# A change to a kernel

A Trainium2 kernel in raw Bass. Each change is traced through the code before it is run; then its result is given, and at the end why.

## The inputs

The reference program's inputs, by name, type and shape:

~~~text
L0_attn_x: float32 [4, 512, 128]
L0_attn_g1: float32 [128]
L0_attn_b1: float32 [128]
L0_attn_Wqkv_a: float32 [128, 384]
L0_attn_bqkv_a: float32 [384]
L0_attn_Wp_a: float32 [128, 128]
L0_attn_bp_a: float32 [128]
L0_attn_Wqkv_s: float32 [128, 384]
L0_attn_bqkv_s: float32 [384]
L0_attn_Wo_s: float32 [128, 128]
L0_attn_bo_s: float32 [128]
L0_attn_Wo: float32 [128, 128]
L0_attn_bo: float32 [128]
L0_attn_gm: float32 [128]
L0_attn_bm: float32 [128]
L0_attn_W1: float32 [128, 512]
L0_attn_b1m: float32 [512]
L0_attn_W2: float32 [512, 128]
L0_attn_b2m: float32 [128]
L0_ffn_attn_norm_w: float32 [128]
L0_ffn_ffn_norm_w: float32 [128]
L0_ffn_qkv_w: float32 [128, 1536]
L0_ffn_qkv_b: float32 [1536]
L0_ffn_proj_w: float32 [1024, 128]
L0_ffn_proj_b: float32 [128]
L0_ffn_attn_sink: float32 [16]
L0_ffn_gate_w: float32 [128, 32]
L0_ffn_gate_b: float32 [32]
L0_ffn_W_up: float32 [32, 128, 256]
L0_ffn_W_down: float32 [32, 128, 128]
~~~

## The kernel

This version passes the check below. Parts that the changes do not touch are left out, as marked.

~~~python
from contextlib import ExitStack
import concourse.bass as bass
from concourse import mybir
F32 = mybir.dt.float32
BF16 = mybir.dt.bfloat16
F16 = mybir.dt.float16
I32 = mybir.dt.int32
U32 = mybir.dt.uint32
ALU = mybir.AluOpType
ACT = mybir.ActivationFunctionType
AX = mybir.AxisListType
P = 128
D = 128
NB, SEQ = 4, 512
BPS = SEQ // P
NBLK = NB * BPS
EPS = 1e-5
HEADS, KVH, DH = 16, 4, 64
# ... lines 19 to 21 left out
PAIRS = HEADS // 2
NE, TOPK, DFF = 32, 4, 128
TILES = NBLK * TOPK + NE
AH, AE = 16, 8
AW = AE + 1
GATHERS = 16
# ... lines 28 to 57 left out
    def link(ins):
        count[0] += 1
        ins.then_inc(sem, 1)
        eng.wait_ge(sem, count[0])
    link.count = count
    return link
def setup(nc, g, w, S):
    with ExitStack() as ctx:
        def sb(name, shape, dt=F32):
            return ctx.enter_context(nc.sbuf_tensor("setup_" + name, shape, dt))
        qkb = sb("qk_bias", [NCH, 2, P])
        narrow = sb("bias_narrow", [16, 4, AE])
        wide = sb("bias_wide", [16, P])
# ... lines 71 to 78 left out
        def halves(t):
            half = KVH * DH
# ... lines 81 to 87 left out
        for dst, at in halves(g.w_qk):
# ... lines 89 to 95 left out
        for dst, at in ((g.w_proj[0:DH, 0:4, :], 0), (g.w_proj[DH:P, 0:4, :], 256),
                        (g.w_proj[0:DH, 4:8, :], 512), (g.w_proj[DH:P, 4:8, :], 768)):
# ... lines 98 to 105 left out
        for kind, (name, at) in enumerate((("L0_attn_bqkv_a", 0), ("L0_attn_bqkv_a", D), ("L0_attn_bqkv_s", 0), ("L0_attn_bqkv_s", D))):
# ... lines 107 to 121 left out
        last = []
        for half in range(2):
# ... lines 124 to 184 left out
                    dve.tensor_scalar(g.dup_bias[:, 17 + at:21 + at], g.dup_bias[:, at:at + 4], g.c.f("cols")[:, sign:sign + 1],
                                      None, ALU.mult)
# ... lines 187 to 198 left out
def residual(pool, g, plus, sem):
    u, wide = g.u[:, :, :], [P, NBLK, D]
    pool.tensor_tensor(u, g.x[:, :, :], g.stat.mean[:, :].unsqueeze(2).broadcast_to(wide), ALU.subtract).then_inc(sem, 1)
    pool.wait_ge(sem, 1)
    pool.tensor_tensor(u, u, g.stat.r[:, :].unsqueeze(2).broadcast_to(wide), ALU.mult).then_inc(sem, 1)
    pool.wait_ge(sem, 2)
    pool.tensor_tensor(u, u, plus.unsqueeze(1).broadcast_to(wide), ALU.add).then_inc(sem, 1)
def normalise(nc, g, S, tag, src):
    st = g.stat
    with ExitStack():
        roots, v_ready, rooted = S(f"{tag}_norm_chain"), S(f"{tag}_norm_var"), S(f"{tag}_norm_sqrt")
        with nc.Block() as block:
            @block.vector
            def _(dve):
                link = chained(dve, roots)
                for i in range(NBLK):
                    last = dve.bn_stats(st.six[:, i, :], src[:, i, :])
                link(last)
                for i in range(NBLK):
                    last = dve.bn_aggr(st.mv[:, i, :], st.six[:, i, :])
                link(last)
                link(dve.tensor_copy(st.mean[:, :], st.mv[:, :, 0]))
                link(dve.tensor_scalar(st.v[:, :], st.mv[:, :, 1], EPS, None, ALU.add))
                def rsqrt(y, v, n):
                    dve.wait_ge(rooted, n)
                    link(dve.reciprocal(y, st.s[:, :]))
                    link(dve.tensor_tensor(st.t[:, :], y, y, ALU.mult))
                    link(dve.tensor_tensor(st.t[:, :], st.t[:, :], v, ALU.mult))
                    link(dve.tensor_scalar(st.t[:, :], st.t[:, :], -0.5, 1.5, ALU.mult, ALU.add))
                    link(dve.tensor_tensor(y, y, st.t[:, :], ALU.mult))
                rsqrt(st.r[:, :], st.v[:, :], 1)
                link(dve.tensor_tensor(st.v2[:, :], st.r[:, :], st.r[:, :], ALU.mult))
                link(dve.tensor_tensor(st.v2[:, :], st.v2[:, :], st.mv[:, :, 1], ALU.mult))
                link(dve.tensor_scalar(st.v2[:, :], st.v2[:, :], EPS, None, ALU.add))
                rsqrt(st.rr[:, :], st.v2[:, :], 2)
                link(dve.tensor_tensor(st.rr[:, :], st.rr[:, :], st.r[:, :], ALU.mult))
            @block.scalar
            def _(act):
                act.wait_ge(roots, 4)
                act.activation(st.s[:, :], st.v[:, :], ACT.Sqrt).then_inc(rooted, 1)
                act.wait_ge(roots, 12)
                act.activation(st.s[:, :], st.v2[:, :], ACT.Sqrt).then_inc(rooted, 1)
def sink_attention(nc, g, S, tag):
    with ExitStack() as ctx:
        def sb(name, shape, dt=F32):
            return ctx.enter_context(nc.sbuf_tensor(f"{tag}_{name}", shape, dt))
        hn = sb("hn", [P, BPS, D])
        hT = sb("hT", [P, SEQ])
        qT = sb("qT", [P, QCH, SEQ])
        kz = sb("kz", [P, KVH, SEQ])
# ... lines 249 to 267 left out
        NP = BPS * PAIRS
# ... lines 269 to 273 left out
        normed, hT_turned, hT_ready = S(tag + "_normed"), S(tag + "_hT_turned"), S(tag + "_hT")
# ... lines 275 to 280 left out
        y_turned, yT_ready, projected, added = S(tag + "_y_turned"), S(tag + "_yT"), S(tag + "_proj"), S(tag + "_added")
        chain, ones, zeroed = S(tag + "_chain"), S(tag + "_ones"), S(tag + "_zeroed")
        centred, u_made = S(tag + "_centred"), S(tag + "_u_made")
        qk_banks = (scores[0:2], turned)
        v_banks = (scores[2], av[0])
        NEXT_NORM, NEXT_TURN, TAIL_TURN, TAIL_PROJECT = 1, 4, 2, 4
# ... lines 287 to 289 left out
        with nc.Block() as block:
            @block.vector
            def _(dve):
                dve.memset(v[:, :, :, DH:VW], 1.0).then_inc(ones, 1)
                def rows_norm(b):
                    blks = bass.DynSlice(b * BPS, BPS)
# ... lines 296 to 300 left out
                def add_proj(b, blk):
# ... lines 302 to 304 left out
                    at = g.u[:, bass.DynSlice(b * BPS + blk, 1), :].rearrange("p o d -> p (o d)")
# ... lines 306 to 329 left out
                def pairs(b, last):
                    n_link = [0]
                    def link(ins):
                        n_link[0] += 1
                        ins.then_inc(chain, 1)
                        dve.wait_ge(chain, b * CHAIN + n_link[0])
                    def row_max(n):
                        blk, pr = divmod(n, PAIRS)
                        k, half = divmod(pr, 2)
                        dve.wait_ge(scored, b * NP + n + 1)
                        w = keys(blk)
                        at = neg[:, blk, 4 * k + half:4 * k + 4:2]
# ... lines 342 to 407 left out
            def _(act):
# ... lines 409 to 420 left out
                def pairs(b, last):
                    def exps(n):
                        blk, pr = divmod(n, PAIRS)
                        k, half = divmod(pr, 2)
# ... lines 425 to 433 left out
                        if half:
                            act.wait_ge(sink_sum, b * NP // 2 + n // 2 + 1)
                            at = sinks[:, blk, 4 * k:4 * k + 4]
# ... lines 437 to 467 left out
            def _(pe):
# ... lines 469 to 515 left out
                def pairs(b, is_last):
                    def score(n):
                        blk, pr = divmod(n, PAIRS)
                        k, half = divmod(pr, 2)
# ... lines 520 to 532 left out
                    def turn(n):
# ... lines 534 to 538 left out
                        for h in range(2):
                            for j in range(nk):
                                at = (h * nk + j) * P
                                last = pe.transpose(turned[n % 2][:, at:at + P], probs[:, n % 2, h, j * P:(j + 1) * P], ident)
                        last.then_inc(p_turned, 1)
                    def mix(n):
                        blk, pr = divmod(n, PAIRS)
                        k, half = divmod(pr, 2)
# ... lines 547 to 554 left out
                        for h in range(2):
                            q = 2 * h + half
                            for j in range(nk):
                                at = (slice(None), blk - nk + 1 + j, kv, slice(None))
# ... lines 559 to 590 left out
def route(nc, g, S, tag):
    c, r = g.c, g.routing
    with ExitStack() as ctx:
        def sb(name, shape, dt=F32):
            return ctx.enter_context(nc.sbuf_tensor(f"{tag}_{name}", shape, dt))
        hn = sb("rms_rows", [P, NBLK, D])
# ... lines 597 to 600 left out
        at = sb("top_at_f", [P, NBLK, 8])
# ... lines 602 to 610 left out
        work = sb("work", [P, NBLK, NE])
# ... lines 612 to 627 left out
        chain, squared, rooted = S(tag + "_r_chain"), S(tag + "_r_squared"), S(tag + "_r_sqrt")
# ... lines 629 to 633 left out
        with nc.Block() as block:
# ... lines 635 to 664 left out
            def _(pe):
# ... lines 666 to 677 left out
                flat = any16[:, :, :].rearrange("p i e -> p (i e)")
# ... lines 679 to 690 left out
            def _(dve):
# ... lines 692 to 721 left out
                dve.tensor_tensor(e4[:, :, :], top[:, :, 0:TOPK], top[:, :, 0:1].broadcast_to([P, NBLK, TOPK]), ALU.subtract).then_inc(exped, 1)
# ... lines 723 to 738 left out
                flat = lambda t: t[:, :, :].rearrange("p e i -> p (e i)")
# ... lines 740 to 754 left out
                link(dve.tensor_scalar(le[:, :], tile_end[:, :], c.f("cols")[:, 0:1], None, ALU.is_le))
# ... lines 756 to 778 left out
                dve.wait_ge(mapped, NBLK * TOPK)
                dve.tensor_copy(r.token[:, :], g.bank[7][:, 0:TILES])
def experts(nc, g, S, tag, before):
    c, r = g.c, g.routing
    U = GATHERS
# ... lines 784 to 787 left out
    with ExitStack() as ctx:
        def sb(name, shape, dt=F32):
            return ctx.enter_context(nc.sbuf_tensor(f"{tag}_{name}", shape, dt))
        idx = sb("tile_tokens", [P, U], U32)
        fence = sb("tile_fence", [1, 1])
        rows = sb("tile_rows", [P, U, D])
# ... lines 794 to 799 left out
        idx_ready = S(tag + "_e_idx")
        gathered = [S(f"{tag}_e_gathered{j}") for j in range(U)]
        stored = [S(f"{tag}_e_stored{j}") for j in range(YR)]
        x_turned, x_ready, upped, silued = (S(tag + "_e_" + n) for n in ("x_turned", "x", "upped", "silu"))
# ... lines 804 to 812 left out
        with nc.Block() as block:
            @block.gpsimd
            def _(pool):
                def gathers(t, first):
                    for q in range(U // 4):
# ... lines 818 to 820 left out
                        pool.tensor_copy(idx[:, 4 * q:4 * q + 4], r.token[:, bass.DynSlice(t * U + 4 * q, 4)]).then_inc(idx_ready, 1)
                        if not first:
                            pool.wait_ge(x_turned, t * U - U + 4 * q + 4)
                        pool.wait_ge(idx_ready, t * (U // 2) + 2 * q + 2)
                        pool.tensor_tensor(fence[:, :], fence[:, :], fence[:, :], ALU.add).then_inc(idx_ready, 1)
                        for j in range(4 * q, 4 * q + 4):
                            pool.indirect_dma_start(out=rows[:, j, :], out_offset=None, in_=g.rows_dram,
                                                    in_offset=bass.IndirectOffsetOnAxis(ap=idx[:, j:j + 1], axis=0)).then_inc(gathered[j], 16)
                pool.memset(fence[:, :], 0.0).then_inc(idx_ready, 1)
# ... lines 830 to 833 left out
            def _(pe):
# ... lines 835 to 841 left out
                def step(s, r8, q, on, n):
# ... lines 843 to 851 left out
                    if on(0):
                        pe.wait_ge(gathered[r8], q * 16 + 16 + gathered_before[r8])
                        if not (isinstance(s, int) and s < 2):
                            pe.wait_ge(x_ready, s - 1)
                        pe.transpose(b_rows[r8 % 2][:, 0:P], rows[:, r8, :], c.ident).then_inc(x_turned, 1)
                    if on(1):
                        pe.wait_ge(x_ready, s)
# ... lines 859 to 877 left out
            def _(act):
                def step(s, r8, q, on, *_):
                    if on(0):
                        act.wait_ge(x_turned, s + 1)
                        if not (isinstance(s, int) and s < 2):
                            act.wait_ge(upped, s - 1)
                        act.activation(rowsT[:, r8 % 2, :], b_rows[r8 % 2][:, 0:P], ACT.Copy, scale=c.col("ffn_w")).then_inc(x_ready, 1)
                    if on(1):
                        act.wait_ge(upped, s)
                        if not (isinstance(s, int) and s < 3):
# ... lines 888 to 891 left out
            def _(dve):
                def step(s, r8, q, on, *_):
                    if on(3):
                        dve.wait_ge(a_turned, s - 2)
                        if not (isinstance(s, int) and s < 5):
                            dve.wait_ge(downed, s - 4)
                        dve.tensor_copy(actT[:, (r8 - 3) % 2, :], b_act[(r8 - 3) % 2][:, 0:P]).then_inc(a_ready, 1)
                    if on(1):
                        dve.wait_ge(silued, s)
                        if not (isinstance(s, int) and s < 5):
# ... lines 902 to 904 left out
                    if on(4):
                        dve.wait_ge(downed, s - 3)
                        if not (isinstance(s, int) and s - 4 < YR):
# ... lines 908 to 911 left out
            def _(sp):
                with sp.Fori(0, TILES // YR) as t:
                    for j in range(YR):
                        sp.wait_ge(y_ready, t * YR + j + 1)
                        sp.dma_start(g.y_dram[bass.DynSlice((t * YR + j) * P, P), :], y[:, j, :]).then_inc(stored[j], 16)
                for j in range(YR):
                    sp.wait_ge(stored[j], TILES // YR * 16)
def combine(nc, g, S, tag, before):
    r = g.routing
    with ExitStack() as ctx:
        def sb(name, shape, dt=F32):
            return ctx.enter_context(nc.sbuf_tensor(f"{tag}_{name}", shape, dt))
        BLKS = COMBINED
        N = BLKS * TOPK
        gathers = TILES // GATHERS
        fetched_before = (gathers + before * (gathers + NBLK // BLKS)) * 16
        idx = sb("c_slots", [P, N], U32)
        fence = sb("c_fence", [1, 1])
        rows = sb("c_rows", [P, N, D])
        weight = sb("c_weight", [P, N])
        idx_ready, added, started = (S(tag + "_c_" + n) for n in ("idx", "added", "started"))
        fetched = [S(f"{tag}_e_gathered{j}") for j in range(N)]
        with nc.Block() as block:
            @block.gpsimd
            def _(pool):
                def turn(t, first):
                    for q in range(BLKS):
                        if not first:
                            pool.wait_ge(added, t * N - N + TOPK * (q + 1))
                        pool.tensor_copy(idx[:, TOPK * q:TOPK * (q + 1)], r.slot[:, bass.DynSlice(t * N + TOPK * q, TOPK)]).then_inc(idx_ready, 1)
                        pool.wait_ge(idx_ready, t * 2 * BLKS + 2 * q + 2)
                        pool.tensor_tensor(fence[:, :], fence[:, :], fence[:, :], ALU.add).then_inc(idx_ready, 1)
                        for j in range(TOPK * q, TOPK * (q + 1)):
                            pool.indirect_dma_start(out=rows[:, j, :], out_offset=None, in_=g.y_dram,
                                                    in_offset=bass.IndirectOffsetOnAxis(ap=idx[:, j:j + 1], axis=0)).then_inc(fetched[j], 16)
                pool.memset(fence[:, :], 0.0).then_inc(idx_ready, 1)
                turn(0, True)
                with pool.Fori(1, NBLK // BLKS) as t:
                    turn(t, False)
            @block.vector
            def _(dve):
                dve.scalar_tensor_tensor(g.x[:, :, :].rearrange("p i d -> p (i d)"), g.u[:, :, :].rearrange("p i d -> p (i d)"), 0.5,
                                         g.x[:, :, :].rearrange("p i d -> p (i d)"), ALU.mult, ALU.add).then_inc(started, 1)
                dve.wait_ge(started, 1)
                with dve.Fori(0, NBLK // BLKS) as t:
                    for j in range(N):
                        dve.wait_ge(fetched[j], t * 16 + 16 + fetched_before)
                        at = g.x[:, bass.DynSlice(t * BLKS + j // TOPK, 1), :].rearrange("p o d -> p (o d)")
                        dve.scalar_tensor_tensor(at, rows[:, j, :], r.weight[:, bass.DynSlice(t * N + j, 1)], at, ALU.mult, ALU.add).then_inc(added, 1)
                        dve.wait_ge(added, t * N + j + 1)
def window_and_linear(nc, g, S):
# ... lines 963 to 968 stand in the diff
        xT = sb("xT", [P, SEQ])
        dup = sb("dup", [P, 4, NCK, SEQ], F16)
        own_a = sb("own_a", [P, 4, NCK, SEQ], F16)
        R = 3
        whole = sb("whole", [P, R, SEQ])
        high = sb("high", [P, R, SEQ], F16)
# ... lines 975 to 983 stand in the diff
        state = sb("state", [P, BPS - 1, AH * AW])
        probs = sb("probs", [P, 2, 2, 2 * P])
        va_high = sb("va_high", [P, BPS, AH, AW], F16)
        va_low = sb("va_low", [P, BPS, AH, AW], F16)
        p_high = sb("p_high", [P, 3, 4, P], F16)
        p_low = sb("p_low", [P, 3, 4, P], F16)
        fence = sb("fence", [P, 2])
# ... lines 991 to 1001 left out
        NP, NQ, NZ, NS = BPS * PAIRS, BPS * 4, 17, 16
        ones, normed, x_turned, x_ready = (S("l_" + n) for n in ("ones", "normed", "x_turned", "x"))
        z_made, z_copied, z_used, q_made = (S("l_" + n) for n in ("z_made", "z_copied", "z_used", "q_made"))
        high_made, dup_v, dup_p, fenced = (S("l_" + n) for n in ("high", "dup_v", "dup_p", "fenced"))
        va_rounded, va_parted, centred = (S("l_" + n) for n in ("va_rounded", "va_parted", "centred"))
        t_made, t_biased, k_exped, t_ready = (S("l_" + n) for n in ("t_made", "t_biased", "k_exped", "t_ready"))
# ... lines 1008 to 1010 left out
        l_scored, l_masked, l_mixed, l_out, w_out = (S("l_" + n) for n in ("l_scored", "l_masked", "l_mixed", "l_out", "w_out"))
        y_turned, yT_ready, m_made, m_ready, projected, added = (
            S("l_" + n) for n in ("y_turned", "yT", "m_made", "m", "projected", "added"))
        chain = S("l_chain")
# ... lines 1015 to 1021 stand in the diff
            if k in BY_DVE:
                eng.wait_ge(dup_v, b * len(BY_DVE) + n)
            else:
                eng.wait_ge(dup_p, b * (NS - len(BY_DVE)) + k + 1 - n)
        def low_rows(kind):
            return c.f("cols")[:, 1:2] if kind in (QA, QS) else c.f("cols")[:, 2:3]
# ... lines 1028 to 1033 left out
            j, up = pr % 4, pr // 4
            return j, 2 * up, (8 * up + j, 8 * up + 4 + j)
        with nc.Block() as block:
            @block.vector
# ... lines 1038 to 1050 stand in the diff
                    bank = tbank[blk]
                    for k, dst in ((1, va), (2, vs)):
                        dve.tensor_tensor(dst[:, blk, :, 0:AE], bank[:, k * D:(k + 1) * D].rearrange("p (h e) -> p h e", e=AE),
                                          g.row[:, a + k * D:a + (k + 1) * D].rearrange("p (h e) -> p h e", e=AE), ALU.add)
                    dve.tensor_tensor(kz[:, blk, :], bank[:, 0:D], g.row[:, a:a + D], ALU.add).then_inc(t_biased, 1)
                def token_keys(b, blk):
                    dve.wait_ge(k_exped, b * BPS + blk + 1)
# ... lines 1058 to 1067 stand in the diff
                def products(b, tail):
                    for k in range(NZ):
                        if k >= 2 * NCK:
                            dve.wait_ge(z_copied, b * NZ + k + 1)
# ... lines 1072 to 1075 left out
                            if k < NS:
                                wait_split(dve, b, k - R)
                            dst = whole[:, k % R, :] if k < NS else qcT[:, :]
                            dve.scalar_tensor_tensor(dst, raised[:, i, :], 1.0, floor[:, i, :], ALU.min, ALU.add).then_inc(q_made, 1)
                        if k - 1 in BY_DVE:
                            dve.wait_ge(high_made, b * NS + k)
# ... lines 1082 to 1089 left out
                        if k == 13:
                            dve.wait_ge(va_rounded, b + 1)
                            dve.tensor_tensor(va_low[:, :, :, :], va[:, :, :, :], va_high[:, :, :, :], ALU.subtract).then_inc(va_parted, 1)
                    dve.wait_ge(st_made, b + 1)
                    dve.tensor_tensor(state[:, :, :], misc[:, 0:(BPS - 1) * AH * AW].rearrange("p (m n) -> p m n", n=AH * AW),
                                      c.f("blockdiag").unsqueeze(1).broadcast_to([P, BPS - 1, AH * AW]), ALU.mult).then_inc(st_ready, 1)
                def pairs(b, last):
                    n_link = [0]
                    def link(ins):
                        n_link[0] += 1
                        ins.then_inc(chain, 1)
                        dve.wait_ge(chain, b * CHAIN + n_link[0])
# ... lines 1102 to 1107 left out
                    def part_probs(n):
                        m = 2 * keys(n // PAIRS)
                        dve.wait_ge(p_rounded, b * NP + n + 1)
                        dve.tensor_tensor(p_low[:, n % 3, 0:m // P, :], turned[n % 2][:, 0:m].rearrange("p (j q) -> p j q", q=P),
                                          p_high[:, n % 3, 0:m // P, :], ALU.subtract).then_inc(p_parted, 1)
                    def causal(m):
# ... lines 1114 to 1116 left out
                        dve.tensor_tensor(linT[:, m % 2], lin_bank[:, :].rearrange("p (h q) -> p h q", q=P),
                                          c.f("causal_t").unsqueeze(1).broadcast_to([P, 4, P]), ALU.mult).then_inc(l_masked, 1)
                    def outs(blk):
# ... lines 1120 to 1124 left out
                        link(dve.reciprocal(den[:, 0, :], a[:, :, AE]))
                        dve.tensor_tensor(yy[:, i, 0, :].rearrange("p (h e) -> p h e", e=AE), a[:, :, 0:AE],
                                          den[:, 0, :].unsqueeze(2).broadcast_to([P, AH, AE]), ALU.mult).then_inc(w_out, 1)
# ... lines 1128 to 1130 left out
                        link(dve.reciprocal(den[:, 1, :], den[:, 1, :]))
                        dve.tensor_tensor(yy[:, i, 1, :].rearrange("p (h e) -> p h e", e=AE), a[:, :, 0:AE],
                                          den[:, 1, :].unsqueeze(2).broadcast_to([P, AH, AE]), ALU.mult).then_inc(l_out, 1)
                    row_max(0)
                    for n in range(NP + 2):
# ... lines 1136 to 1138 left out
                            part_probs(n - 1)
                        if n < NP and n % 2 == 0:
                            causal(n // 2)
                        if n >= PAIRS + 1 and (n - PAIRS - 1) % PAIRS == 0:
# ... lines 1143 to 1151 stand in the diff
                    pairs(b, False)
                    products(b + 1, b)
                pairs(NB - 1, True)
                add_proj(NB - 1, BPS - 1)
            @block.sync
            def _(sp):
                sp.wait_ge(zeroed, 1)
                def place(b):
                    for k in (2 * NCK - 2, 2 * NCK - 1):
                        wait_split(sp, b, k)
                    for j in range(4):
                        rows = slice(32 * j, 32 * j + 32)
                        sp.dma_start(own_a[rows, j, :, :], dup[rows, KA, :, :]).then_inc(placed, 16)
# ... lines 1165 to 1168 left out
            def _(pool):
                pool.memset(own_a[:, :, :, :], 0.0).then_inc(zeroed, 1)
                pool.memset(fence[:, :], 0.0).then_inc(fenced, 1)
                pool.wait_ge(fenced, 1)
                def splits(b, before):
                    mine = [k for k in range(NS) if k not in BY_DVE]
                    for i, k in enumerate(mine):
                        if i:
                            pool.wait_ge(dup_p, b * len(mine) + i)
                        elif before:
                            pool.wait_ge(dup_p, b * len(mine))
                        if k < 2 * NCK:
                            pool.wait_ge(z_copied, b * NZ + k + 1)
                        else:
# ... lines 1183 to 1194 stand in the diff
                def copy_y(b, blk):
                    act.wait_ge(y_turned, b * BPS + blk + 1)
                    act.activation(yT[:, :, :], misc[:, 0:2 * P].rearrange("p (j q) -> p j q", q=P), ACT.Copy).then_inc(yT_ready, 1)
                def copy_m(b, blk):
                    act.wait_ge(m_made, b * BPS + blk + 1)
                    act.activation(mT[:, :], misc[:, 0:P], ACT.Identity, bias=c.col("bp_a")).then_inc(m_ready, 1)
                def products(b, tail):
                    for k in range(NZ):
# ... lines 1203 to 1210 left out
                        else:
                            if k >= 10:
                                act.wait_ge(q_made, b * 9 + k - 10 + 1)
                            act.activation(raised[:, k % 2, :], zbank[k % 4][:, :], ACT.Exp, bias=bias).then_inc(z_copied, 1)
# ... lines 1215 to 1221 left out
                        if k == 3 and tail is not None:
                            copy_m(tail, BPS - 1)
                        if 6 <= k < 6 + BPS:
                            blk = k - 6
# ... lines 1226 to 1232 stand in the diff
                    def exps(n):
                        blk, pr = divmod(n, PAIRS)
                        act.wait_ge(maxed, b * NP + n + 1)
                        if n >= 2:
                            act.wait_ge(p_turned, b * NP + n - 1)
                        w = keys(blk)
                        for h in range(2):
                            last = act.activation(probs[:, n % 2, h, 0:w], scores[n % 2][:, h * w:(h + 1) * w], ACT.Exp,
# ... lines 1241 to 1250 left out
                    for n in range(NP + 1):
                        if n < NP:
                            exps(n)
                        if n >= 1:
                            round_probs(n - 1)
                        m = n - PAIRS - 3
                        if n < NP and m >= 0 and m % PAIRS == 0:
# ... lines 1258 to 1265 stand in the diff
                    pairs(b, False)
                    products(b + 1, b)
                pairs(NB - 1, True)
                copy_y(NB - 1, BPS - 1)
                copy_m(NB - 1, BPS - 1)
            @block.tensor
            def _(pe):
                pe.wait_ge(ones, 2)
                def turn_rows(b):
                    pe.wait_ge(normed, b + 1)
                    for j in range(BPS):
                        last = pe.transpose(misc[:, j * P:(j + 1) * P], hn[:, j, :], c.ident)
                    last.then_inc(x_turned, 1)
                def turn_y(b, blk):
                    pe.wait_ge(l_out, b * BPS + blk + 1)
                    if blk:
                        pe.wait_ge(added, b * BPS + blk)
# ... lines 1283 to 1292 left out
                def products(b, tail):
                    pe.wait_ge(x_ready, b + 1)
                    for k in range(NZ):
# ... lines 1296 to 1304 left out
                        lhs = g.w_dup[:, kind, ck * P:(ck + 1) * P] if k < NS else g.w_qs[:, :]
                        pe.matmul(zbank[k % 4][:, :], lhs, xT[:, :], start=True, stop=True).then_inc(z_made, 1)
                        if tail is not None:
# ... lines 1308 to 1313 left out
                            if k == 6:
                                pe.wait_ge(added, tail * BPS + BPS)
# ... lines 1316 to 1318 left out
                    pe.wait_ge(t_ready, b * BPS + BPS)
                    for m in range(BPS - 1):
                        for j in range(m + 1):
                            last = pe.matmul(misc[:, m * AH * AW:(m + 1) * AH * AW], ktok[:, j, :],
                                             vs[:, j].rearrange("p h e -> p (h e)"), start=j == 0, stop=j == m)
                    last.then_inc(st_made, 1)
                def pairs(b, is_last):
# ... lines 1326 to 1337 left out
                    def turn(n):
# ... lines 1339 to 1343 left out
                        for h in range(2):
                            for j in range(nk):
                                at = (h * nk + j) * P
                                last = pe.transpose(turned[n % 2][:, at:at + P], probs[:, n % 2, h, j * P:(j + 1) * P], c.ident)
                        last.then_inc(p_turned, 1)
                    def mix(n):
# ... lines 1350 to 1356 left out
                        for h, head in enumerate(pair_heads(pr)[2]):
                            for j in range(nk):
                                at = (slice(None), blk - nk + 1 + j, head, slice(None))
                                for i, (p, vv) in enumerate(((p_high, va_low), (p_low, va_high), (p_high, va_high))):
                                    last = pe.matmul(win_out[:, head * AW:(head + 1) * AW], p[:, n % 3, h * nk + j, :], vv[at],
                                                     start=j == 0 and i == 0, stop=j == nk - 1 and i == 2)
                        last.then_inc(mixed, 1)
                    def lin_score(m):
# ... lines 1365 to 1367 left out
                        else:
                            wait_split(pe, b, NS - 1)
                        rows = slice(32 * j, 32 * j + 32)
                        cols = slice(blk * P, (blk + 1) * P)
                        for ck in range(4):
                            last = pe.matmul(lin_bank[:, ck * P:(ck + 1) * P], dup[rows, KS, ck, cols], dup[rows, QS, ck, cols],
# ... lines 1374 to 1390 left out
                    for n in range(NP + 2):
# ... lines 1392 to 1395 left out
                        if n < NP and n % 2 == 0:
                            lin_score(n // 2)
                        if n >= 2:
                            mix(n - 2)
# ... lines 1400 to 1409 stand in the diff
                            if m % PAIRS == 2:
                                merge(b, m // PAIRS)
                            if m % PAIRS == 4:
                                project(b, m // PAIRS)
                turn_rows(0)
# ... lines 1415 to 1422 left out
def mlp(nc, g, S):
    with ExitStack() as ctx:
        def sb(name, shape, dt=F32):
            return ctx.enter_context(nc.sbuf_tensor("m_" + name, shape, dt))
        NCK = DM // P
        hn = sb("hn", [P, BPS, D])
# ... lines 1429 to 1431 left out
        start, normed, turned, hT_ready, upped, gelued, downed, added, chain = (
            S("m_" + n) for n in ("start", "normed", "turned", "hT", "upped", "gelu", "downed", "added", "chain"))
        rows, ups, downs = g.bank[0], g.bank[1:5], g.bank[5:7]
        with nc.Block() as block:
            @block.vector
            def _(dve):
                dve.tensor_tensor(g.x[:, :, :], g.x[:, :, :], g.u[:, :, :], ALU.add).then_inc(start, 1)
                dve.wait_ge(start, 1)
                dve.tensor_tensor(g.x[:, :, :], g.x[:, :, :], c.row("b2m").unsqueeze(1).broadcast_to([P, NBLK, D]), ALU.add).then_inc(start, 1)
                dve.wait_ge(start, 2)
                with dve.Fori(0, NB) as b:
                    blks = bass.DynSlice(b * BPS, BPS)
                    dve.tensor_tensor(hn[:, :, :], g.u[:, blks, :],
                                      g.stat.mean[:, blks].unsqueeze(2).broadcast_to([P, BPS, D]), ALU.subtract).then_inc(chain, 1)
                    dve.wait_ge(chain, b + 1)
                    dve.tensor_tensor(hn[:, :, :], hn[:, :, :],
                                      g.stat.r[:, blks].unsqueeze(2).broadcast_to([P, BPS, D]), ALU.mult).then_inc(normed, 1)
                    dve.wait_ge(turned, b + 1)
                    dve.tensor_scalar(hT[:, :], rows[:, :], c.col("gm"), c.col("bm"), ALU.mult, ALU.add).then_inc(hT_ready, 1)
                    for blk in range(BPS):
                        dve.wait_ge(downed, b * BPS + blk + 1)
                        at = g.x[:, bass.DynSlice(b * BPS + blk, 1), :].rearrange("p o d -> p (o d)")
                        dve.tensor_tensor(at, downs[blk % 2][:, 0:D], at, ALU.add).then_inc(added, 1)
# ... lines 1455 to 1461 left out
            def _(pe):
                with pe.Fori(0, NB) as b:
                    pe.wait_ge(normed, b + 1)
                    for j in range(BPS):
                        last = pe.transpose(rows[:, j * P:(j + 1) * P], hn[:, j, :], c.ident)
# ... lines 1467 to 1471 left out
                    for blk in range(BPS):
                        if blk >= 2:
                            pe.wait_ge(added, b * BPS + blk - 1)
# ... lines 1475 to 1478 left out
                    pe.wait_ge(added, b * BPS + BPS)
def build(nc, w, out):
    with ExitStack() as ctx:
        g = Shared()
        def sb(name, shape, dt=F32):
            return ctx.enter_context(nc.sbuf_tensor(name, shape, dt))
        half_sems = {}
        def S(name):
            if name[:3] not in ("f1_", "f2_"):
                return ctx.enter_context(nc.semaphore(name))
            if name[3:] not in half_sems:
                half_sems[name[3:]] = ctx.enter_context(nc.semaphore("ffn_" + name[3:]))
            return half_sems[name[3:]]
# ... lines 1492 to 1512 left out
        g.row = sb("row", [P, NROW])
        g.neg_sink = sb("neg_sink", [P, HEADS])
        g.qk_bias = sb("qk_bias", [P, 2 * NCH])
        g.bank = [ctx.enter_context(nc.psum_tensor(f"bank{i}", [P, 512], F32)) for i in range(8)]
        st = g.stat = Shared()
        st.six = sb("st_six", [P, NBLK, 6])
        st.mv = sb("st_mv", [P, NBLK, 2])
        st.mean, st.v, st.v2, st.s, st.t, st.r, st.rr = (
            sb("st_" + n, [P, NBLK]) for n in ("mean", "var", "var2", "root", "work", "r", "rr"))
        r = g.routing = Shared()
        r.weight = ctx.enter_context(nc.sbuf_tensor("route_weight", [P, NBLK * TOPK], F32))
        r.slot = ctx.enter_context(nc.sbuf_tensor("route_slot", [P, NBLK * TOPK], U32))
        r.token = ctx.enter_context(nc.sbuf_tensor("route_token", [P, TILES], U32))
        r.owner = ctx.enter_context(nc.sbuf_tensor("route_owner", [1, P], I32))
        iota16 = g.iota16 = sb("iota16", [P, TILES + P], F16)
        g.rows_dram = nc.dram_tensor("rows", (NBLK * P, D), F32, kind="Internal").ap()
        g.y_dram = nc.dram_tensor("expert_rows", (TILES * P, D), F32, kind="Internal").ap()
        def f(name):
            a, b = CONST_F32[name]
            return g.const[:, a:b]
# ... lines 1533 to 1541 left out
        c.row = lambda name: g.row[:, ROWS[name][0]:ROWS[name][1]]
        c.row_bv = c.row("bv")
        c.iota_t16, c.iota_s16 = iota16[:, 0:TILES], iota16[:, TILES:TILES + P]
        setup(nc, g, w, S)
        for half, tag in enumerate(("f1", "f2")):
            if tag == "f2":
# ... lines 1548 to 1550 left out
                        for name, sem in half_sems.items():
                            if not name.startswith("e_gathered"):
                                pool.sem_clear(sem)
            normalise(nc, g, S, tag, g.x)
# ... lines 1555 to 1563 stand in the diff
        stored = S("stored")
        with nc.Block() as block:
            @block.sync
            def _(sp):
# ... lines 1568 to 1574 left out
def _constants():
# ... lines 1576 to 1582 left out
    inv = (1.0 / np.float32(150000.0) ** (np.arange(0, DH, 2, dtype=np.float32) / np.float32(DH))).astype(np.float32)
    pos = (np.arange(SEQ, dtype=np.float32) / np.float32(32.0)).astype(np.float32)
    ang = (pos[None, :] * inv[(p % DH) // 2][:, None]).astype(np.float32)
# ... lines 1586 to 1589 left out
    put("iota_t", np.arange(TILES)[None, :])
    t = (p % 32) // AE
    put("cols", np.stack([p, -(t >= 2).astype(np.float32), -(t % 2 == 1).astype(np.float32)], 1))
# ... lines 1593 to 1595 left out
    put("blockdiag", np.repeat(hd[:, None] == np.arange(AH)[None, :], AW, axis=1))
# ... lines 1597 to 1631 left out
~~~

## The check

Each version is built for the chip and then run in the instruction-level simulator with its race detector on. The run must end, and the outputs must be finite and agree with the reference within bounds. A version can fail by a data race, a semaphore race, a deadlock, NaN or inf, wrong values, a read of memory that it has not written, or a refusal by the build. The simulator fills memory that was never written with NaN and refuses most reads of bytes that still belong to an earlier tile.

## Change 1, to the kernel above

~~~diff
--- before.py
+++ after.py
@@ -963,6 +963,21 @@
     with ExitStack() as ctx:
         def sb(name, shape, dt=F32):
             return ctx.enter_context(nc.sbuf_tensor("l_" + name, shape, dt))
+        r = g.routing
+        slots = sb("slots", [P, 2 * TOPK], U32)
+        weights = sb("weights", [P, 2 * TOPK])
+        fetched_rows = sb("fetched_rows", [P, 2 * TOPK, D])
+        six = sb("six", [P, BPS, 6])
+        mv = sb("mv", [P, BPS, 2])
+        mean = sb("mean", [P, BPS])
+        both, roots, inv, work = (sb(n, [P, 2 * BPS]) for n in ("vars", "roots", "inverses", "newton"))
+        r1, r2 = sb("r1", [P, BPS]), sb("r2", [P, BPS])
+        u_rows = sb("u_rows", [P, BPS, D])
+        idx_ready, summed, started = (S("f1_c_" + n) for n in ("idx", "added", "started"))
+        fetched = [S(f"f1_e_gathered{j}") for j in range(2 * TOPK)]
+        fetched_before = TILES // GATHERS * 16
+        FETCH, SUMS, STATS, RES = 3, 5, 14, 5
+        stat_chain, var_ready, rooted = S("l_stat_chain"), S("l_vars"), S("l_rooted")
         QA, KA, QS, KS = range(4)
         NCK = 4
         hn = sb("hn", [P, BPS, D])
@@ -975,9 +990,8 @@
         raised = sb("raised", [P, 2, SEQ])
         floor = sb("floor", [P, 2, SEQ])
         qcT = sb("qcT", [P, SEQ])
+        kz = sb("kz", [P, BPS, D])
         ktok = sb("ktok", [P, BPS, D])
-        kz = sb("kz", [P, BPS, D])
-        ke = sb("ke", [P, BPS, D])
         kf = sb("kf", [P, 2, D])
         va = sb("va", [P, BPS, AH, AW])
         vs = sb("vs", [P, BPS, AH, AW])
@@ -1015,7 +1029,7 @@
         zeroed, placed = S("l_zeroed"), S("l_placed")
         CHAIN, NLINK = 12, BPS
         keyed, u_made = S("l_keyed"), S("l_u_made")
-        NEXT_NORM, NEXT_TURN = 1, 4
+        NEXT_STATS, NEXT_NORM, NEXT_TURN = 20, 22, 24
         BY_DVE = (1, 3, 5, 7)
         def wait_split(eng, b, k):
             n = sum(i <= k for i in BY_DVE)
@@ -1038,13 +1052,46 @@
             def _(dve):
                 dve.memset(va[:, :, :, AE:AW], 1.0).then_inc(ones, 1)
                 dve.memset(vs[:, :, :, AE:AW], 1.0).then_inc(ones, 1)
+                def statistics(b):
+                    n_link = [0]
+                    def link(ins):
+                        n_link[0] += 1
+                        ins.then_inc(stat_chain, 1)
+                        dve.wait_ge(stat_chain, b * STATS + n_link[0])
+                    dve.wait_ge(summed, b * (BPS * SUMS) + BPS * SUMS)
+                    link(dve.tensor_copy(work[:, 0:1], mv[:, 0, 0:1]))
+                    if not isinstance(b, int):
+                        dve.wait_ge(u_made, b * RES)
+                        link(dve.tensor_copy(work[:, 0:1], mv[:, 0, 0:1]))
+                    else:
+                        link(dve.tensor_copy(work[:, 1:2], mv[:, 0, 0:1]))
+                    for i in range(BPS):
+                        last = dve.bn_stats(six[:, i, :], g.x[:, bass.DynSlice(b * BPS + i, 1), :].rearrange("p o d -> p (o d)"))
+                    link(last)
+                    for i in range(BPS):
+                        last = dve.bn_aggr(mv[:, i, :], six[:, i, :])
+                    link(last)
+                    dve.tensor_copy(mean[:, :], mv[:, :, 0])
+                    link(dve.tensor_scalar(both[:, 0:BPS], mv[:, :, 1], EPS, None, ALU.add))
+                    link(dve.reciprocal(both[:, BPS:], both[:, 0:BPS]))
+                    link(dve.tensor_tensor(both[:, BPS:], both[:, BPS:], mv[:, :, 1], ALU.mult))
+                    dve.tensor_scalar(both[:, BPS:], both[:, BPS:], EPS, None, ALU.add).then_inc(var_ready, 1)
+                    dve.wait_ge(rooted, b + 1)
+                    link(dve.reciprocal(inv[:, :], roots[:, :]))
+                    link(dve.tensor_tensor(work[:, :], inv[:, :], inv[:, :], ALU.mult))
+                    link(dve.tensor_tensor(work[:, :], work[:, :], both[:, :], ALU.mult))
+                    link(dve.tensor_scalar(work[:, :], work[:, :], -0.5, 1.5, ALU.mult, ALU.add))
+                    link(dve.tensor_tensor(inv[:, :], inv[:, :], work[:, :], ALU.mult))
+                    dve.tensor_copy(r1[:, :], inv[:, 0:BPS])
+                    link(dve.tensor_tensor(r2[:, :], inv[:, 0:BPS], inv[:, BPS:], ALU.mult))
+                    assert n_link[0] == STATS - 1, n_link[0]
+                    link(dve.tensor_copy(work[:, 0:1], mv[:, 0, 0:1]))
                 def rows_norm(b):
-                    blks = bass.DynSlice(b * BPS, BPS)
-                    dve.tensor_tensor(hn[:, :, :], g.x[:, blks, :],
-                                      g.stat.mean[:, blks].unsqueeze(2).broadcast_to([P, BPS, D]), ALU.subtract).then_inc(centred, 1)
+                    dve.tensor_tensor(hn[:, :, :], g.x[:, bass.DynSlice(b * BPS, BPS), :],
+                                      mean[:, :].unsqueeze(2).broadcast_to([P, BPS, D]), ALU.subtract).then_inc(centred, 1)
                     dve.wait_ge(centred, b + 1)
                     dve.tensor_tensor(hn[:, :, :], hn[:, :, :],
-                                      g.stat.rr[:, blks].unsqueeze(2).broadcast_to([P, BPS, D]), ALU.mult).then_inc(normed, 1)
+                                      r2[:, :].unsqueeze(2).broadcast_to([P, BPS, D]), ALU.mult).then_inc(normed, 1)
                 def token_rows(b, blk):
                     dve.wait_ge(t_made, b * BPS + blk + 1)
                     a = ROWS["bk_s"][0]
@@ -1058,10 +1105,10 @@
                     i = blk % 2
                     dve.tensor_scalar(kf[:, i, :], kz[:, blk, :], LIN_ONE - 1.0, LIN_ONE - 1.0, ALU.add, ALU.max).then_inc(keyed, 1)
                     dve.wait_ge(keyed, b * NLINK + blk + 1)
-                    dve.scalar_tensor_tensor(ktok[:, blk, :], ke[:, blk, :], 1.0, kf[:, i, :], ALU.min, ALU.add).then_inc(t_ready, 1)
+                    dve.scalar_tensor_tensor(ktok[:, blk, :], ktok[:, blk, :], 1.0, kf[:, i, :], ALU.min, ALU.add).then_inc(t_ready, 1)
                 def add_proj(b, blk):
                     if blk == 0:
-                        dve.wait_ge(u_made, 3)
+                        dve.wait_ge(u_made, b * RES + RES)
                     dve.wait_ge(projected, b * BPS + blk + 1)
                     at = g.u[:, bass.DynSlice(b * BPS + blk, 1), :].rearrange("p o d -> p (o d)")
                     dve.tensor_tensor(at, misc[:, 0:D], at, ALU.add).then_inc(added, 1)
@@ -1143,9 +1190,14 @@
                             outs((n - PAIRS - 1) // PAIRS)
                         if n >= PAIRS + 7 and n < NP and (n - PAIRS - 7) % PAIRS == 0:
                             add_proj(b, (n - PAIRS - 7) // PAIRS)
+                        if n == NEXT_STATS and not last:
+                            statistics(b + 1)
                         if n == NEXT_NORM and not last:
                             rows_norm(b + 1)
                     assert n_link[0] == CHAIN, n_link[0]
+                flat = lambda t: t[:, :, :].rearrange("p i d -> p (i d)")
+                dve.scalar_tensor_tensor(flat(g.x), flat(g.u), 0.5, flat(g.x), ALU.mult, ALU.add).then_inc(started, 1)
+                statistics(0)
                 rows_norm(0)
                 products(0, None)
                 with dve.Fori(0, NB - 1) as b:
@@ -1183,12 +1235,67 @@
                             pool.wait_ge(high_made, b * NS + k + 1)
                         pool.tensor_tensor(fence[:, 0:1], fence[:, 1:2], fence[:, 1:2], ALU.add).then_inc(fenced, 1)
                         split(pool, k).then_inc(dup_p, 1)
+                def hold():
+                    return pool.tensor_tensor(fence[:, 0:1], fence[:, 1:2], fence[:, 1:2], ALU.add)
+                def fetch(b):
+                    def gather(q):
+                        a = q % 2 * TOPK
+                        at = bass.DynSlice(b * (BPS * TOPK) + q * TOPK, TOPK)
+                        pool.tensor_copy(slots[:, a:a + TOPK], r.slot[:, at]).then_inc(idx_ready, 1)
+                        pool.tensor_copy(weights[:, a:a + TOPK], r.weight[:, at]).then_inc(idx_ready, 1)
+                        pool.wait_ge(idx_ready, b * (BPS * FETCH) + q * FETCH + 2)
+                        hold().then_inc(idx_ready, 1)
+                        for j in range(a, a + TOPK):
+                            pool.indirect_dma_start(out=fetched_rows[:, j, :], out_offset=None, in_=g.y_dram,
+                                                    in_offset=bass.IndirectOffsetOnAxis(ap=slots[:, j:j + 1], axis=0)).then_inc(fetched[j], 16)
+                    def add_up(q):
+                        a = q % 2 * TOPK
+                        n = b * (BPS * SUMS) + q * SUMS
+                        rows = fetched_rows[:, a:a + TOPK, :]
+                        for j in range(a, a + TOPK):
+                            pool.wait_ge(fetched[j], b * 32 + (q // 2 * 16 + 16 + fetched_before))
+                        pool.tensor_tensor(rows, rows, weights[:, a:a + TOPK].unsqueeze(2).broadcast_to([P, TOPK, D]), ALU.mult).then_inc(summed, 1)
+                        pool.wait_ge(summed, n + 1)
+                        pool.tensor_tensor(rows[:, 0:2, :], rows[:, 0:2, :], rows[:, 2:4, :], ALU.add).then_inc(summed, 1)
+                        pool.wait_ge(summed, n + 2)
+                        pool.tensor_tensor(rows[:, 0, :], rows[:, 0, :], rows[:, 1, :], ALU.add).then_inc(summed, 1)
+                        pool.wait_ge(summed, n + 3)
+                        hold().then_inc(summed, 1)
+                        at = g.x[:, bass.DynSlice(b * BPS + q, 1), :].rearrange("p o d -> p (o d)")
+                        pool.tensor_tensor(at, rows[:, 0, :], at, ALU.add).then_inc(summed, 1)
+                        pool.wait_ge(summed, n + 5)
+                    for q in range(BPS):
+                        gather(q)
+                        if q:
+                            add_up(q - 1)
+                    add_up(BPS - 1)
+                def residual_rows(b):
+                    wide = [P, BPS, D]
+                    blks = bass.DynSlice(b * BPS, BPS)
+                    pool.wait_ge(normed, b + 1)
+                    hold().then_inc(u_made, 1)
+                    pool.tensor_tensor(u_rows[:, :, :], g.x[:, blks, :], mean[:, :].unsqueeze(2).broadcast_to(wide), ALU.subtract).then_inc(u_made, 1)
+                    pool.wait_ge(u_made, b * RES + 2)
+                    pool.tensor_tensor(u_rows[:, :, :], u_rows[:, :, :], r1[:, :].unsqueeze(2).broadcast_to(wide), ALU.mult).then_inc(u_made, 1)
+                    pool.wait_ge(u_made, b * RES + 3)
+                    pool.tensor_tensor(u_rows[:, :, :], u_rows[:, :, :], c.row("bo").unsqueeze(1).broadcast_to(wide), ALU.add).then_inc(u_made, 1)
+                    pool.wait_ge(u_made, b * RES + 4)
+                    hold().then_inc(fenced, 1)
+                    pool.tensor_copy(g.u[:, blks, :], u_rows[:, :, :]).then_inc(u_made, 1)
+                    pool.wait_ge(u_made, b * RES + 5)
+                pool.wait_ge(started, 1)
+                fetch(0)
                 splits(0, False)
-                residual(pool, g, c.row("bo"), u_made)
+                residual_rows(0)
                 with pool.Fori(0, NB - 1) as b:
+                    fetch(b + 1)
                     splits(b + 1, True)
+                    residual_rows(b + 1)
             @block.scalar
             def _(act):
+                def roots_of(b):
+                    act.wait_ge(var_ready, b + 1)
+                    act.activation(roots[:, :], both[:, :], ACT.Sqrt).then_inc(rooted, 1)
                 def scale_rows(b):
                     act.wait_ge(x_turned, b + 1)
                     act.activation(xT[:, :], misc[:, :], ACT.Identity, scale=c.col("g1"), bias=c.col("b1")).then_inc(x_ready, 1)
@@ -1226,7 +1333,7 @@
                             act.wait_ge(t_biased, b * BPS + blk + 1)
                             if blk >= 2:
                                 act.wait_ge(t_ready, b * BPS + blk - 1)
-                            act.activation(ke[:, blk, :], kz[:, blk, :], ACT.Exp).then_inc(k_exped, 1)
+                            act.activation(ktok[:, blk, :], kz[:, blk, :], ACT.Exp).then_inc(k_exped, 1)
                         if k == 11:
                             act.activation(va_high[:, :, :, :], va[:, :, :, :], ACT.Copy).then_inc(va_rounded, 1)
                 def pairs(b, last):
@@ -1258,8 +1365,11 @@
                             copy_y(b, m // PAIRS)
                         if n < NP and m >= 0 and m % PAIRS == 2:
                             copy_m(b, m // PAIRS)
+                        if n == NEXT_STATS + 1 and not last:
+                            roots_of(b + 1)
                         if n == NEXT_TURN + 1 and not last:
                             scale_rows(b + 1)
+                roots_of(0)
                 scale_rows(0)
                 products(0, None)
                 with act.Fori(0, NB - 1) as b:
@@ -1400,10 +1510,11 @@
                         if n >= 2 and n % 2 == 0:
                             lin_mix(n // 2 - 1)
                         if n == NEXT_TURN and not is_last:
+                            pe.wait_ge(added, b * BPS + 2)
                             turn_rows(b + 1)
                         m = n - PAIRS - 2
                         if m >= 0 and n < NP:
-                            if m == 0 and not is_last:
+                            if m == 2 * PAIRS and not is_last:
                                 pe.wait_ge(x_ready, b + 2)
                             if m % PAIRS == 0:
                                 turn_y(b, m // PAIRS)
@@ -1555,9 +1666,9 @@
             sink_attention(nc, g, S, tag)
             route(nc, g, S, tag)
             experts(nc, g, S, tag, half)
-            combine(nc, g, S, tag, half)
-            if tag == "f1":
-                normalise(nc, g, S, "l", g.x)
+            if tag == "f2":
+                combine(nc, g, S, tag, half)
+            else:
                 window_and_linear(nc, g, S)
                 normalise(nc, g, S, "m", g.u)
                 mlp(nc, g, S)
~~~

### Trace

1. The diff, hunk by hunk.
 - Head of `window_and_linear`: new SBUF tensors (`slots`, `weights`, `fetched_rows`, `six`, `mv`, `mean`, `both`, `roots`, `inv`, `work`, `r1`, `r2`, `u_rows`), the f1 semaphores `c_idx`, `c_added`, `c_started` and `e_gathered0..7`, three new `l_` semaphores.
 - `ke` goes and `kz` moves; `ktok` takes the exp.
 - `NEXT_STATS`, `NEXT_NORM`, `NEXT_TURN` become 20, 22, 24.
 - DVE: new `statistics`; `rows_norm` reads `mean` and `r2`; `add_proj` waits on `b * RES + RES`; a prologue updates `g.x`.
 - Pool: `fetch`, `residual_rows`, `hold`.
 - ACT: `roots_of`; exp into `ktok`.
 - PE: a wait on `added` before `turn_rows`; the `x_ready` wait moves to `m == 2 * PAIRS`.
 - `build`: `combine` runs only for f2, and `normalise` "l" is dropped.

2. Gather counts. TILES = 16*4+32 = 96, so `fetched_before` = 96//16*16 = 96. For b=0, q=0 and 1 wait for 112 on slots 0..3 and 4..7; q=2 and 3 wait for 128. For b=3, q=3: 96+16+16+96 = 224 = 96+8*16. Each semaphore gets eight increments here. Does that match f2's `fetched_before`? It adds `NBLK // BLKS` increments, which is eight if COMBINED is 2; that constant's line is left out.

3. Reuse of `slots`, `weights` and `fetched_rows`. The order is gather 0, gather 1, add 0, gather 2, add 1, gather 3, add 2, add 3. Gather 2 rewrites columns 0..3 after add 0 waited for those four gathers and for `summed` 5. `idx_ready` for q=2 waits 8 = 6+2, and only eight increments have been issued by then, so the target needs both copies. The slot race closes on `pool.wait_ge(fetched[j], ...)`.

4. `add_up` sums. The waits are n+1, n+2, n+3 and n+5 against mult, add, add, hold, add. For b=1, q=0, n=20, after `pool.wait_ge(summed, n + 5)` of the previous trip. Each GpSimd op reads only after a completion wait. `g.x` has the DVE prologue before it, closed by `pool.wait_ge(started, 1)`.

5. `residual_rows`. `u_made` per batch: hold 1, subtract 2, multiply 3, add 4, copy 5. `mean` and `r1` could be overwritten by the next `statistics`; for b+1=1 that waits for `u_made` 5, which is the previous batch's copy. `add_proj(b, 0)` waits for the same 5 before touching `g.u`.

6. `statistics` link count, b=0. The two opening copies are 1 and 2; bn_stats 3; bn_aggr 4; variance 5; reciprocal 6; multiply 7; then `var_ready`; reciprocal 8; 9, 10, 11 and 12 are the Newton chain; `r2` is 13. The assert wants STATS-1 = 13, which holds; the closing copy makes 14. The next batch starts from 14. `roots` is read only after `rooted`.

7. Is there a deadlock between `statistics(b + 1)` and `roots_of`? DVE stops at n=20 for ACT's n=21. ACT then needs `exps(21)`, `round_probs(20)` and `copy_m(b, 1)` (m = 21-11 = 10). PE's merge for block 1 is at n=20 (m=10), and its inputs come from DVE trips up to 19 and ACT up to 19. Where `row_max(n + 1)` stands in the DVE loop is left out; nothing printed forms a cycle.

8. `misc`. PE uses it for block 1 at n=18, 20 and 22, then `turn_rows` at 24 after `added` reaches `b*4+2`; DVE's `add_proj(b, 1)` runs at n=23. ACT scales at 25, and PE's next `turn_y` is at n=26, m=16 = 2*PAIRS, exactly where `x_ready` is awaited. That bank is ordered by these two waits.

9. `ktok` in place of `ke`: ACT writes, DVE waits for `k_exped`, then reads and writes the same bytes, and PE reads after `t_ready`. For the next batch, the previous state matmuls precede `x_turned`, which ACT awaited. No open order remains.

10. New names against first writers. `slots`, `weights`, `fetched_rows`, `roots`, `inv`, `r1`, `r2` and `u_rows` are each written before their reads. `mv` is different. The first line after the `summed` wait is `link(dve.tensor_copy(work[:, 0:1], mv[:, 0, 0:1]))`. On `statistics(0)`, which runs before the loop, who has written `mv`? The only writer is `dve.bn_aggr(mv[:, i, :], six[:, i, :])`, two links later in the same call. There is no memset of `mv`, while `fence` has `pool.memset(fence[:, :], 0.0)` before its use as a dummy operand.

11. Could another name cover these bytes? `g.stat.mv` is a different tensor (`st_mv`). The new `mv` is allocated inside this function, after earlier scopes such as `experts` have closed, so its bytes are either never written or left over from an earlier tensor. The `else` branch for integer b repeats the read into `work[:, 1:2]`. The copied value is harmless: `work` is fully rewritten by `link(dve.tensor_tensor(work[:, :], inv[:, :], inv[:, :], ALU.mult))`. The read itself still takes place, though, and the check refuses a read of unwritten or stale bytes. On batches 1 to 3, `mv` holds the previous batch's values, so only the first call is exposed.

12. Remaining operands: Pool ops touch SBUF only, ACT's Sqrt is SBUF to SBUF, and the added space is roughly `fetched_rows` 4096 plus `u_rows` 2048 less `ke` 2048 bytes; the total cannot be formed.

13. Weighing. Semaphore arithmetic, reuse and bank order close on printed lines. The read of `mv` before any write happens on every schedule, at the first DVE copy of `statistics(0)`, before any output exists. The forecast is a refusal of that read. The doubt is that the value is discarded and that leftover finite bytes might be tolerated, in which case nothing printed would fail.

Verdict before the run: it reads memory that it has not written, or goes out of bounds (chance of passing: 30 in 100).

### Result

The version read memory that it had not written, or went out of bounds.

~~~text
RuntimeError: Attempt to read data for sbuf tensor l_mv (id: 113) accessed memory that's potentially conflicting with
  - f1_tile_rows (line 790, 
~~~

## Trying a fix

Steps 10 and 11 found this fault. `l_mv` in the message is the new `mv`, read by the opening copies of `statistics(0)` before `bn_aggr` fills it; `f1_tile_rows` is `rows` in `experts`, whose bytes it now occupies. The message is cut after "line 790".

~~~diff
--- before.py
+++ after.py
@@ -1060,10 +1060,10 @@
                         dve.wait_ge(stat_chain, b * STATS + n_link[0])
                     dve.wait_ge(summed, b * (BPS * SUMS) + BPS * SUMS)
-                    link(dve.tensor_copy(work[:, 0:1], mv[:, 0, 0:1]))
+                    link(dve.memset(work[:, 0:1], 0.0))
                     if not isinstance(b, int):
                         dve.wait_ge(u_made, b * RES)
-                        link(dve.tensor_copy(work[:, 0:1], mv[:, 0, 0:1]))
+                        link(dve.memset(work[:, 0:1], 0.0))
                     else:
-                        link(dve.tensor_copy(work[:, 1:2], mv[:, 0, 0:1]))
+                        link(dve.memset(work[:, 1:2], 0.0))
                     for i in range(BPS):
                         last = dve.bn_stats(six[:, i, :], g.x[:, bass.DynSlice(b * BPS + i, 1), :].rearrange("p o d -> p (o d)"))
~~~

The opening instructions now only write `work`, which the Newton chain rewrites in full, so `mv` is first read after `bn_aggr` and its link. Both paths still make two links, and the assert still sees 13. The closing copy reads a written `mv`. No tensor or semaphore is added. The remaining risk is a race or deadlock in the new overlap of batches, which the early refusal hid; the printed counts show none. Chance of passing: 80 in 100.

The patched version failed with a data race.

~~~text
RaceCondition: Single-core race (core 0)
WRITE(l_fence) without proper synchronization with prior op WRITE(l_fence) which is Pool instruction #275, but this WRITE is only synchronized with Pool instructions through #274.
Prior Instruction I-8583 :  PL TensorTensor wait:S[l_high]>=16 out=[dt.float32@l_fence_set:[[2, 128], [1, 1]]] in=[dt.float32@l_fence_set+1:[[2, 128], [1, 1]], dt.float32@l_fence_set+1:[[2, 128], [1, 1]]] op=AluOpType.add  update:S[l_fenced]++1
Current Instruction I-8586 :  PL TensorTensor wait:S[l_normed]>=1 out=[dt.float32@l_fence_set:[[2, 128], [1, 1]]] in=[dt.float32@l_fence_set+1:[[2, 128], [1, 1]], dt.float32@l_fence_set+1:[[2, 128], [1, 1]]] op=AluOpType.add  update:S[l_u_made]++1
~~~

### A second try, on top of the first

The first try's fault is gone: the run passes `statistics(0)`, and another fault that it hid now shows. By the message, Pool instruction #275 (I-8583, behind `l_high` >= 16) writes `l_fence`, and I-8586 (behind `l_normed` >= 1, incrementing `l_u_made`) writes it again, synchronized only through #274. The first is the fence of the last split, k = 15; the second is the opening `hold()` that the change added in `residual_rows`. Each fence in `splits` follows a wait on the previous split's `dup_p`, but nothing waits for the twelfth. `normed` comes from DVE and orders none of it. The repair needs a wait for all 12 splits of the batch, NS less the four of `BY_DVE`, before that `hold()`. The other holds follow an `idx_ready`, `summed` or `u_made` wait that covers the fence write before them.

~~~diff
--- before.py
+++ after.py
@@ -1273,4 +1273,5 @@
                     wide = [P, BPS, D]
                     blks = bass.DynSlice(b * BPS, BPS)
+                    pool.wait_ge(dup_p, (b + 1) * (NS - len(BY_DVE)))
                     pool.wait_ge(normed, b + 1)
                     hold().then_inc(u_made, 1)
~~~

The last split follows its fence on Pool, so `dup_p` at 12 * (b + 1) covers both. For batch 0 the target is 12, for batch 3 it is 48, all issued by Pool itself before the wait, so no cycle arises through it. No space or count changes. What remains is a race in the loop batches, where `ktok`, `misc` and the batch statistics are reused; the printed waits appear to close these, but parts are left out. Chance of passing: 73 in 100.

The patched version passed the check.

The run confirms both patches together, not on a chip; neither was proven alone. They cure both faults: the read of `mv` is gone and the missing order is there. The subtract can no longer start before the last split ends.

The first forecast said "the printed counts show none"; the printed `hold()` after `splits` was unordered. In the second cause, "Each fence in `splits`" fails for i = 0 of batch 0, which the last `summed` wait covers, and "nothing waits for the twelfth" fails in the next batch: `pool.wait_ge(dup_p, b * len(mine))`. The `before` wait is now redundant.

## Why change 1 failed

The first rule comes from the check: most reads of bytes that still belong to an earlier tensor are refused, even for a discarded value. Before the change no printed line of this function used a tensor of its own as a dummy source before writing it; the statistics came from `normalise`, whose `bn_aggr` wrote `st_mv` first.

On a chip only the checker objects to this read: the copied value is discarded, because `work[:, :]` is rewritten from `inv` before anything reads it. Not run.

The second rule comes from the race detector: when both are Pool instructions, a write must still be ordered after the prior write to the same bytes, by a wait or an explicit drain. Before the change the printed lines wrote `fence` only in its memset and in `splits`. The next batch began with `pool.wait_ge(dup_p, b * len(mine))`, and `residual` never touched `fence`. Both racing writes put the sum of two zeros into `fence[:, 0:1]`, which no printed line reads, so by the printed lines the missing order could not change a value.

The trace in hindsight. Steps 10 and 11 decided the first failure.

Step 10 is false in one count: `bn_aggr` comes "two links later". By step 6 the first copy is link 1 and `bn_aggr` link 4, so three later; two is right only from the second copy.

Step 13 is false where it says that the semaphore arithmetic and reuse close on printed lines, and that otherwise nothing printed would fail: the order between the last fence of `splits` and the first `hold()` of `residual_rows` was open. Step 5 counted that `hold()` in `u_made` and did not look at the bytes it writes.

The other numbers recount: 96, 112, 128 and 224, the 14 links, the `misc` trips, the 4096 and 2048 bytes. Step 2 rested on the unseen `COMBINED`, step 7 on the unseen place of `row_max`; the patched version ended without a deadlock and passed.

The first result settles the doubt of step 13: leftover bytes are refused even when the value is thrown away. It also settles step 11's alternative: the bytes were left over from an earlier tensor.

To carry over. When a change adds an instruction whose result is discarded, check both of its ends: a freshly allocated source, such as `mv` here, must be written before even a dummy copy reads it, and a dummy destination shared by Pool instructions, such as `fence`, needs each write ordered after the one before it by an explicit drain or by a wait that covers that earlier write; the wait on `normed` stood between the two writes and did not.
